# A change to a kernel

A Trainium2 kernel in Tile for eight cores. Each change is traced through the code before it is run; then its result is given, and at the end why.

## The inputs

From the reference program:

~~~python
kernel_name = 'mk_flamingo_gated_d1_seqx_r8_c419df'
~~~

The reference program's inputs, by name, type and shape, before any split over the cores:

~~~text
x: bfloat16 [8, 256, 128]
ctx_1024: bfloat16 [8, 512, 128]
g_xattn: bfloat16 [1]
g_ffn: bfloat16 [1]
L0_xattn_ln_gamma: bfloat16 [128]
L0_xattn_ln_beta: bfloat16 [128]
L0_xattn_w_q: bfloat16 [128, 1024]
L0_xattn_w_kv: bfloat16 [128, 2048]
L0_xattn_w_out: bfloat16 [1024, 128]
L0_xattn_b_out: bfloat16 [128]
L0_xattn_gate: bfloat16 [1]
L0_ffn_gate_w: bfloat16 [128, 8]
L0_ffn_w1: bfloat16 [8, 128, 512]
L0_ffn_w2: bfloat16 [8, 512, 128]
~~~

## The kernel

This version passes the check below.

~~~python
import math
from concourse import bass, mybir
from concourse.libnrt import PhysicalAddress, get_dma_mask_from_physical, logical_to_physical_core_id
_AX = ("core_a", "core_b", "hbm")
F32 = mybir.dt.float32
BF = mybir.dt.bfloat16
I32 = mybir.dt.int32
ACT = mybir.ActivationFunctionType
ALU = mybir.AluOpType
ENG = mybir.EngineType
X = mybir.AxisListType.X
def input_shard_spec():
    return {"x": (_AX, None, None), "ctx_1024": (_AX, None, None)}
def kernel(tc, ins, outs):
    nc = tc.nc
    out = outs[0]
    V, S, G, T = nc.vector, nc.scalar, nc.gpsimd, nc.tensor
    NP = 8
    CAP = 160.0
    EPS = 1e-5
    with (
        tc.manual_schedule(engines={ENG.PE, ENG.Activation, ENG.DVE}),
        tc.sbuf_pool(name="const", bufs=1) as cp,
        tc.sbuf_pool(name="work", bufs=3) as wp,
        tc.psum_pool(name="ps_j", bufs=4) as psj,
    ):
        S.preload_act_table_set("natural_log_exp_and_others")
        x_sb = cp.tile([128, 2, 128], BF, name="x_sb")
        ctx_sb = cp.tile([128, 4, 128], BF, name="ctx_sb")
        wqa = cp.tile([128, 256], BF, name="wqa")
        wqb = cp.tile([128, 768], BF, name="wqb")
        wka = cp.tile([128, 256], BF, name="wka")
        wkb = cp.tile([128, 768], BF, name="wkb")
        wv = cp.tile([128, 1024], BF, name="wv")
        wo = cp.tile([128, 8, 128], BF, name="wo")
        w1 = cp.tile([128, 8, 512], BF, name="w1")
        w2 = cp.tile([128, 8, 4, 128], BF, name="w2")
        gw = cp.tile([128, 8], BF, name="gw")
        gb = cp.tile([128, 2], BF, name="gb")
        bcol = cp.tile([128, 1], BF, name="bcol")
        gta = cp.tile([128, 2], BF, name="gta")
        gtf = cp.tile([128, 1], BF, name="gtf")
        nc.sync.dma_start(out=x_sb[:], in_=ins["x"][0].rearrange("(p q) d -> p q d", q=2))
        nc.scalar.dma_start(out=ctx_sb[:], in_=ins["ctx_1024"][0].rearrange("(p k) d -> p k d", k=4))
        nc.sync.dma_start(out=wka[:], in_=ins["L0_xattn_w_kv"][:, 0:256])
        nc.scalar.dma_start(out=gb[:, 0:1], in_=ins["L0_xattn_ln_gamma"][:].unsqueeze(1))
        nc.sync.dma_start(out=gb[:, 1:2], in_=ins["L0_xattn_ln_beta"][:].unsqueeze(1))
        nc.sync.dma_start(out=wqa[:], in_=ins["L0_xattn_w_q"][:, 0:256])
        nc.sync.dma_start(out=wv[:], in_=ins["L0_xattn_w_kv"][:, 1024:2048])
        nc.sync.dma_start(out=wkb[:], in_=ins["L0_xattn_w_kv"][:, 256:1024])
        nc.sync.dma_start(out=wqb[:], in_=ins["L0_xattn_w_q"][:, 256:1024])
        nc.sync.dma_start(out=wo[:], in_=ins["L0_xattn_w_out"].rearrange("(c p) d -> p c d", p=128))
        nc.sync.dma_start(out=w1[:], in_=ins["L0_ffn_w1"].rearrange("e d f -> d e f"))
        nc.sync.dma_start(out=w2[:], in_=ins["L0_ffn_w2"].rearrange("e (p c) d -> p e c d", c=4))
        ident = cp.tile([128, 128], BF, name="ident")
        tri = cp.tile([128, 128], BF, name="tri")
        ones = cp.tile([128, 256], BF, name="ones")
        onef = cp.tile([128, 1], F32, name="onef")
        gg = cp.tile([128, 18], BF, name="gg")
        gxg = cp.tile([128, 18], BF, name="gxg")
        gf = cp.tile([128, 9], F32, name="gf")
        gfx = cp.tile([128, 9], F32, name="gfx")
        bcc = cp.tile([128, 1], F32, name="bcc")
        bcb = cp.tile([128, 128], BF, name="bcb")
        warm = cp.tile([128, 512], BF, name="warm")
        wgt = cp.tile([128, 2, 8], F32, name="wgt")
        eps1 = cp.tile([128, 1], F32, name="eps1")
        eps2 = cp.tile([128, 1], F32, name="eps2")
        every = cp.tile([128, 8, 256], BF, name="every")
        allc = cp.tile([128, 8, 8], BF, name="allc")
        rmask = cp.tile([128, 8, 8], BF, name="rmask")
        vaug = cp.tile([128, 4, 16, 66], BF, name="vaug")
        V.memset(ones[:], 1.0)
        V.memset(warm[:], 0.0)
        V.memset(eps1[:], EPS)
        V.memset(eps2[:], EPS * EPS)
        V.memset(onef[:], 1.0)
        V.memset(vaug[:, :, :, 64:65], 1.0)
        V.memset(gf[:, 8:9], 1.0 / 128)
        G.dma_start(out=gta[:, 0:1], in_=ins["g_xattn"][:].partition_broadcast(128))
        G.dma_start(out=gta[:, 1:2], in_=ins["L0_xattn_gate"][:].partition_broadcast(128))
        G.affine_select(out=ident[:], in_=ones[:, 0:128], compare_op=ALU.is_equal, fill=0.0, base=0, pattern=[[-1, 128]], channel_multiplier=1)
        G.dma_start(out=bcol[:], in_=ins["L0_xattn_b_out"][:].unsqueeze(1))
        G.dma_start(out=gw[:], in_=ins["L0_ffn_gate_w"][:, :])
        G.dma_start(out=gtf[:], in_=ins["g_ffn"][:].partition_broadcast(128))
        pid = nc.partition_id()
        tabd = nc.inline_tensor(_rank_table(), name="rank_table")
        G.dma_start(out=rmask[:].rearrange("p r e -> p (r e)"), in_=tabd[bass.ds(pid, 1), :].rearrange("a b -> (a b)").partition_broadcast(128))
        def warmup(n, cols=512):
            d = psj.tile([128, 512], F32, name="wu", tag="pj")
            for i in range(n):
                T.matmul(d[:, 0:cols], ones[:, 0:128], warm[:, 0:cols], start=True, stop=True)
        warmup(5)
        ctxT = cp.tile([128, 512], BF, name="ctxT")
        tp = psj.tile([128, 4, 128], BF, name="tp", tag="pj")
        for k in range(4):
            T.transpose(tp[:, k, :], ctx_sb[:, k, :], ident[:])
        st = cp.tile([128, 2, 6], F32, name="st")
        mv = cp.tile([128, 2, 2], F32, name="mv")
        r1 = cp.tile([128, 2], F32, name="r1")
        xh = cp.tile([128, 2, 128], BF, name="xh")
        xc = cp.tile([128, 2, 128], BF, name="xc")
        for q in range(2):
            V.bn_stats(st[:, q, :], x_sb[:, q, :])
        for q in range(2):
            V.bn_aggr(mv[:, q, :], st[:, q, :])
        S.activation(r1[:], mv[:, :, 1], ACT.Ln, bias=eps2[:], scale=1.0 + EPS)
        S.activation(r1[:], r1[:], ACT.Exp, scale=-0.5)
        S.copy(ctxT[:], tp[:].rearrange("p a b -> p (a b)"))
        gbf = cp.tile([128, 2], F32, name="gbf")
        for q in range(2):
            V.tensor_scalar(xh[:, q, :], x_sb[:, q, :], mv[:, q, 0:1], r1[:, q:q + 1], op0=ALU.subtract, op1=ALU.mult)
        V.tensor_copy(gbf[:], gb[:])
        for q in range(2):
            G.tensor_scalar(xc[:, q, :], x_sb[:, q, :], mv[:, q, 0:1], None, op0=ALU.subtract)
        tga = cp.tile([128, 2], F32, name="tga")
        tgf = cp.tile([128, 1], F32, name="tgf")
        gx = cp.tile([128, 1], F32, name="gx")
        def tanh(dst, src):
            S.activation(dst[:], src[:], ACT.Exp, scale=2.0)
            S.activation(dst[:], dst[:], ACT.Ln, bias=onef[:])
            S.activation(dst[:], dst[:], ACT.Exp, scale=-1.0)
            G.tensor_scalar(dst[:], dst[:], -2.0, 1.0, op0=ALU.mult, op1=ALU.add)
        tanh(tga, gta)
        G.tensor_tensor(gx[:], tga[:, 0:1], tga[:, 1:2], op=ALU.mult)
        for q in range(2):
            ks = slice(q * 64, q * 64 + 64)
            G.affine_select(out=tri[ks].rearrange("p (a b) -> p a b", a=2), in_=ones[ks, 0:128].rearrange("p (a b) -> p a b", a=2), compare_op=ALU.is_ge, fill=0.0, base=-q, pattern=[[1, 2], [2, 64]], channel_multiplier=-2)
        G.iota(wgt[:], pattern=[[0, 2], [-1, 8]], base=8, channel_multiplier=0, allow_small_or_imprecise_dtypes=True)
        G.memset(allc[:], 0.0)
        wsa = cp.tile([128, 8, 64], F32, name="wsa")
        wsb = cp.tile([128, 8, 32], F32, name="wsb")
        woc = cp.tile([128, 8, 128], BF, name="woc")
        G.tensor_tensor(wsa[:], wo[:, :, 0:64], wo[:, :, 64:128], op=ALU.add)
        a, b, n = wsa, wsb, 32
        while n >= 1:
            G.tensor_tensor(b[:, :, 0:n], a[:, :, 0:n], a[:, :, n:2 * n], op=ALU.add)
            a, b, n = b, a, n // 2
        G.tensor_scalar(a[:, :, 0:1], a[:, :, 0:1], 1.0 / 128, None, op0=ALU.mult)
        wof = cp.tile([128, 8, 128], F32, name="wof")
        G.tensor_tensor(wof[:], wo[:], a[:, :, 0:1].to_broadcast([128, 8, 128]), op=ALU.subtract)
        G.tensor_scalar(woc[:], wof[:], gx[:], None, op0=ALU.mult)
        G.memset(every[:], 0.0)
        xT = cp.tile([128, 256], BF, name="xT")
        qT = cp.tile([128, NP, 256], BF, name="qT")
        kT = cp.tile([128, NP, 512], BF, name="kT")
        recall = cp.tile([128, NP, 2, 2, 1], F32, name="recall")
        aTall = cp.tile([128, NP, 2, 128], BF, name="aTall")
        x2 = cp.tile([128, 2, 128], F32, name="x2")
        xcT = cp.tile([128, 256], BF, name="xcT")
        xr = cp.tile([128, 256], BF, name="xr")
        woT = cp.tile([128, 8, 128], BF, name="woT")
        wgg = cp.tile([128, 8, 18], BF, name="wgg")
        pts, pvs, ats = {}, {}, {}
        def proj_k(p, ev=None):
            a = psj.tile([128, 512], F32, name="kq", tag="pj")
            w = wka[:, p * 128:(p + 1) * 128] if p < 2 else wkb[:, (p - 2) * 128:(p - 1) * 128]
            T.matmul(a[:], w, ctxT[:], start=True, stop=True)
            (ev or V.tensor_copy)(kT[:, p, :], a[:])
        def proj_q(p, n=2, ev=None):
            b = psj.tile([128, n, 256], F32, name="qq", tag="pj")
            for i in range(n):
                r = p + i
                w = wqa[:, r * 128:(r + 1) * 128] if r < 2 else wqb[:, (r - 2) * 128:(r - 1) * 128]
                T.matmul(b[:, i], w, xT[:], start=True, stop=True)
            (ev or V.tensor_copy)(qT[:, p:p + n, :], b[:])
        def proj_v(j, kk):
            a = psj.tile([128, 2, 4, 64], F32, name="vv", tag="pj")
            for i in range(2):
                k = kk * 2 + i
                T.matmul(a[:, i], ctxT[:, k * 128:(k + 1) * 128], wv[:, j * 256:j * 256 + 256], start=True, stop=True)
            V.tensor_copy(vaug[:, kk * 2:kk * 2 + 2, j * 4:j * 4 + 4, 0:64], a[:])
        with (
            tc.psum_pool(name="ps_s", bufs=2) as pss,
        ):
            def smm(p, kh):
                sc = pss.tile([128, 2, 2, 256], F32, name="sc", tag="sc")
                for i in range(2):
                    kc = kh * 2 + i
                    for h in range(2):
                        T.matmul(sc[:, h, i, :], kT[h * 64:h * 64 + 64, p, kc * 128:(kc + 1) * 128], qT[h * 64:h * 64 + 64, p, :], start=True, stop=True)
                pts[p, kh] = sc
            def sexp(p, kh):
                pt = wp.tile([128, 2, 2, 256], BF, name="pt", tag="pt", bufs=5)
                S.activation(pt[:], pts[p, kh][:], ACT.Exp, scale=0.125)
                pts[p, kh] = pt
            def pvmm(p, kh):
                if kh == 0:
                    pvs[p] = psj.tile([128, 2, 2, 65], F32, name="pv", tag="pj")
                pv, pt = pvs[p], pts[p, kh]
                for i in range(2):
                    kc = kh * 2 + i
                    for h in range(2):
                        for q in range(2):
                            first = kh == 0 and i == 0 and h == 0 and q == 0
                            T.matmul(pv[:, q, h, :], pt[:, h, i, q * 128:(q + 1) * 128], vaug[:, kc, 2 * p + h, 0:65], start=first, stop=(kc == 3), skip_group_check=True)
            def norm(p):
                pv = pvs[p]
                V.reciprocal(recall[:, p], pv[:, :, :, 64:65])
                at = wp.tile([128, 2, 2, 64], BF, name="at", tag="at")
                V.tensor_tensor(at[:], pv[:, :, :, 0:64], recall[:, p].to_broadcast([128, 2, 2, 64]), op=ALU.mult)
                ats[p] = at
            def outp(p, copy=True):
                at = ats[p]
                ta = psj.tile([128, 2, 128], BF, name="ta", tag="pj")
                for q in range(2):
                    T.transpose(ta[:, q, :], at[:, q, :, :].rearrange("p h d -> p (h d)"), ident[:])
                if copy:
                    V.tensor_copy(aTall[:, p], ta[:])
                ats[p] = ta
            def outT(opT, p):
                if p < 0:
                    for q in range(2):
                        T.matmul(opT[:].rearrange("p (h q j) -> p q h j", h=2, q=2)[:, q], xc[:, q, :], ident[:].rearrange("p (h j) -> p h j", h=2), start=(q == 0), stop=False, skip_group_check=True)
                else:
                    T.matmul(opT[:], woc[:, p, :], aTall[:, p].rearrange("p a b -> p (a b)"), start=False, stop=(p == NP - 1), skip_group_check=True)
            def evx(opT, q):
                S.activation(xcT[:, q * 128:(q + 1) * 128], opT[:, q * 128:(q + 1) * 128], ACT.Identity, bias=bcc[:])
            def logits(lg, p):
                for q in range(2):
                    if p < 0:
                        T.matmul(lg[:, q, :], bcb[:], gxg[:], start=(q == 0), stop=False, skip_group_check=True)
                        T.matmul(lg[:, q, :], xr[:, q * 128:(q + 1) * 128], gg[:], start=False, stop=False, skip_group_check=True)
                    else:
                        T.matmul(lg[:, q, :], aTall[:, p, q, :], wgg[:, p, :], start=False, stop=(p == NP - 1), skip_group_check=True)
            def small():
                gm = psj.tile([128, 9], F32, name="gm", tag="pj")
                T.matmul(gm[:, 0:8], ones[:, 0:128], gw[:], start=True, stop=True)
                T.matmul(gm[:, 8:9], ones[:, 0:128], bcol[:], start=True, stop=True)
                V.scalar_tensor_tensor(gf[:, 0:8], gm[:, 0:8], -1.0 / 128, gw[:], op0=ALU.mult, op1=ALU.add)
                V.scalar_tensor_tensor(bcc[:], gm[:, 8:9], -1.0 / 128, bcol[:], op0=ALU.mult, op1=ALU.add)
                G.tensor_copy(gg[:, 0:9], gf[:])
                G.tensor_tensor(gg[:, 9:18], gf[:], gg[:, 0:9], op=ALU.subtract)
                G.tensor_scalar(gfx[:], gf[:], gx[:], None, op0=ALU.mult)
                G.tensor_copy(gxg[:, 0:9], gfx[:])
                G.tensor_tensor(gxg[:, 9:18], gfx[:], gxg[:, 0:9], op=ALU.subtract)
                G.tensor_scalar(bcc[:], bcc[:], gx[:], None, op0=ALU.mult)
                G.tensor_copy(bcb[:], bcol[:].to_broadcast([128, 128]))
            warmup(1)
            tx = psj.tile([128, 2, 128], BF, name="tx", tag="pj")
            for q in range(2):
                T.transpose(tx[:, q, :], xh[:, q, :], ident[:])
            V.tensor_scalar(xT[:].rearrange("p (h q j) -> p q h j", h=2, q=2), tx[:].rearrange("p q (h j) -> p q h j", h=2), gbf[:, 0:1], gbf[:, 1:2], op0=ALU.mult, op1=ALU.add)
            proj_k(0, S.copy)
            txr = pss.tile([128, 2, 128], BF, name="txr", tag="sc")
            for q in range(2):
                T.transpose(txr[:, q, :], x_sb[:, q, :], ident[:])
            S.copy(xr[:].rearrange("p (h q j) -> p q h j", h=2, q=2), txr[:].rearrange("p q (h j) -> p q h j", h=2))
            proj_q(0, 1)
            proj_k(1, None)
            smm(0, 0)
            sexp(0, 0)
            proj_q(1, 1)
            proj_v(0, 0)
            smm(0, 1)
            sexp(0, 1)
            proj_v(0, 1)
            proj_k(2)
            small()
            def wot(i):
                tw = psj.tile([128, 4, 128], BF, name="tw", tag="pj")
                for c in range(4):
                    T.transpose(tw[:, c, :], wo[:, i * 4 + c, :], ident[:])
                V.tensor_copy(woT[:, i * 4:i * 4 + 4, :], tw[:])
            def wog():
                wp_ = psj.tile([128, 8, 18], F32, name="wp_", tag="pj")
                for c in range(8):
                    T.matmul(wp_[:, c, :], woT[:, c, :], gxg[:], start=(c == 0), stop=True, skip_group_check=True)
                wf = cp.tile([128, 8, 9], F32, name="wf")
                V.tensor_reduce(wf[:], wp_[:].rearrange("p c (h e) -> p c e h", h=2), axis=X, op=ALU.add)
                G.tensor_copy(wgg[:, :, 0:9], wf[:])
                G.tensor_tensor(wgg[:, :, 9:18], wf[:], wgg[:, :, 0:9], op=ALU.subtract)
            before = {1: [lambda: proj_k(4)], 2: [lambda: proj_k(5)], 3: [lambda: proj_k(6)], 4: [lambda: proj_k(7)], 5: [lambda: wot(0)], 6: [lambda: wot(1)]}
            after = {
                0: [lambda: proj_v(1, 0), lambda: proj_k(3), lambda: proj_q(3, 1, S.copy)],
                1: [lambda: proj_v(1, 1), lambda: proj_q(4, 1, S.copy)],
                2: [lambda: proj_v(2, 0), lambda: proj_q(5, 1, S.copy)],
                3: [lambda: proj_v(2, 1), lambda: proj_q(6, 1, S.copy)],
                4: [lambda: proj_v(3, 0), lambda: proj_q(7, 1)],
                5: [lambda: proj_v(3, 1)],
                6: [wog, lambda: tanh(tgf, gtf)],
            }
            for p in range(NP - 1):
                smm(p + 1, 0)
                sexp(p + 1, 0)
                smm(p + 1, 1)
                if p == 0:
                    proj_q(2, 1)
                sexp(p + 1, 1)
                if p > 0:
                    outp(p - 1)
                for f in before.get(p, []):
                    f()
                pvmm(p, 0)
                pvmm(p, 1)
                norm(p)
                for f in after.get(p, []):
                    f()
            p = NP - 1
            pvmm(p, 0)
            pvmm(p, 1)
            outp(p - 1, False)
            lg = psj.tile([128, 2, 18], F32, name="lg", tag="pj")
            g1 = cp.tile([128, NP * 4], F32, name="g1")
            g2 = cp.tile([128, NP * 4], F32, name="g2")
            good = cp.tile([128, 1], F32, name="good")
            ngood = cp.tile([1, 1], I32, name="ngood")
            rcf = recall[:].rearrange("p a b c d -> p (a b c d)")
            pv = pvs[p]
            V.reciprocal(recall[:, p], pv[:, :, :, 64:65])
            tas, tz = [], []
            for q in range(2):
                at = wp.tile([128, 2, 64], BF, name="at", tag="at")
                V.tensor_tensor(at[:], pv[:, q, :, 0:64], recall[:, p, q].to_broadcast([128, 2, 64]), op=ALU.mult)
                tas.append(at)
                if q == 0:
                    V.tensor_scalar(g1[:], rcf, 1e-30, None, op0=ALU.is_ge)
            S.copy(aTall[:, p - 1], ats[p - 1][:])
            opT = psj.tile([128, 256], F32, name="opT", tag="pj")
            for i in range(-1, 4):
                outT(opT, i)
            for q in range(2):
                ta = pss.tile([128, 128], BF, name="ta", tag="sc")
                T.transpose(ta[:], tas[q][:].rearrange("p h d -> p (h d)"), ident[:])
                tz.append(ta)
                outT(opT, 4 + q)
            V.scalar_tensor_tensor(g2[:], rcf, 1e30, g1[:], op0=ALU.is_le, op1=ALU.mult, accum_out=good[:])
            for q in range(2):
                V.tensor_copy(aTall[:, p, q], tz[q][:])
            gp = psj.tile([1, 1], F32, name="gp", tag="pj")
            T.matmul(gp[:], good[:], onef[:], start=True, stop=True)
            S.copy(ngood[:], gp[:])
            outT(opT, 6)
            outT(opT, p)
            evx(opT, 0)
            for i in range(-1, 3):
                logits(lg, i)
            flag = nc.values_load(ngood[:], min_val=0, max_val=128 * NP * 4, skip_runtime_bounds_check_because="the value is only compared, never used as an address")
            with tc.If(flag < 128 * NP * 4):
                _exact_attention(tc, nc, cp, pss, NP, qT, kT, vaug, ident, aTall)
                for i in range(-1, NP):
                    outT(opT, i)
                    if i < 3:
                        logits(lg, i)
                evx(opT, 0)
            evx(opT, 1)
        with (
            tc.psum_pool(name="ps_h", bufs=3) as psh,
            tc.psum_pool(name="ps_y", bufs=1) as psy,
        ):
            st2 = cp.tile([128, 2, 6], F32, name="st2")
            mv2 = cp.tile([128, 2, 2], F32, name="mv2")
            r2 = cp.tile([128, 2], F32, name="r2")
            lv = cp.tile([128, 2], F32, name="lv")
            lgs = cp.tile([128, 2, 9], F32, name="lgs")
            mx = cp.tile([128, 2, 1], F32, name="mx")
            ls = cp.tile([128, 2, 8], F32, name="ls")
            eq = cp.tile([128, 2, 8], F32, name="eq")
            m2 = cp.tile([128, 2, 1], F32, name="m2")
            oh = cp.tile([128, 2, 8], BF, name="oh")
            ohf = cp.tile([128, 2, 8], F32, name="ohf")
            xm = cp.tile([128, 8, 128], BF, name="xm")
            cnt = cp.tile([128, 8], BF, name="cnt")
            om = cp.tile([128, 8, 8], F32, name="om")
            off = cp.tile([128, 1, 8], F32, name="off")
            pe = cp.tile([128, 2, 8], F32, name="pe")
            pr = cp.tile([128, 2], F32, name="pr")
            rt = cp.tile([128, 2], F32, name="rt")
            rs = cp.tile([128, 2], F32, name="rs")
            lw = cp.tile([128, 2], F32, name="lw")
            ps_ = cp.tile([128, 2, 8], F32, name="ps_")
            pos = cp.tile([128, 2, 1], F32, name="pos")
            wt = cp.tile([128, 2], F32, name="wt")
            yacc = cp.tile([128, 1, 128], F32, name="yacc")
            y = cp.tile([128, 2, 128], BF, name="y")
            NS = 16
            DVE_RELU = (5, 7, 11)
            hbs, yps, yts = {}, {}, {}
            def mm1(h, s):
                q, e = divmod(s, 8)
                for c in range(4):
                    T.matmul(h[:, c, :], w1[:, e, c::4], xm[:, e, :] if q else xcT[:, 0:128], start=True, stop=True)
            def ffn1(s):
                h = psh.tile([128, 4, 128], F32, name="h", tag="h")
                mm1(h, s)
                hb = wp.tile([128, 4, 128], BF, name="hb", tag="hb", bufs=6)
                if s in DVE_RELU:
                    V.tensor_scalar_max(hb[:], h[:], 0.0)
                else:
                    S.activation(hb[:], h[:], ACT.Relu)
                hbs[s] = hb
            def ffn2(s):
                e = s % 8
                if s == 0:
                    yts[0] = psy.tile([128, 4, 128], F32, name="yp", tag="yp")
                elif s == 8:
                    yts[2] = psj.tile([128, 128], F32, name="yj", tag="pj")
                elif s == 4:
                    yts[1] = psj.tile([128, 4, 128], F32, name="yj", tag="pj")
                dst = yts[s // 4][:, s % 4, :] if s < 8 else yts[2][:]
                for c in range(4):
                    T.matmul(dst, hbs[s][:, c, :], w2[:, e, c, :], start=(c == 0 and s in (0, 4, 8)), stop=(c == 3), skip_group_check=True)
            def comb4(t, eng):
                z = wp.tile([128, 4, 128], BF, name="z", tag="z", bufs=3)
                q, b = divmod(t, 2)
                V.tensor_tensor(z[:], yts[t][:], ohf[:, q, b * 4:b * 4 + 4].unsqueeze(2).to_broadcast([128, 4, 128]), op=ALU.mult)
                eng.tensor_tensor(z[:, 0:2], z[:, 0:2], z[:, 2:4], op=ALU.add)
                eng.tensor_tensor(z[:, 0], z[:, 0], z[:, 1], op=ALU.add)
                return z
            tx2 = psj.tile([128, 2, 128], BF, name="tx2", tag="pj")
            ffn1(0)
            ffn1(1)
            for i in range(3, NP):
                logits(lg, i)
            for q in range(2):
                T.transpose(tx2[:, q, :], xcT[:, q * 128:(q + 1) * 128], ident[:])
            V.tensor_reduce(lgs[:], lg[:].rearrange("p q (h e) -> p q e h", h=2), axis=X, op=ALU.add)
            V.reduce_max(mx[:], lgs[:, :, 0:8], axis=X)
            V.tensor_tensor(ls[:], lgs[:, :, 0:8], mx[:].to_broadcast([128, 2, 8]), op=ALU.subtract)
            V.scalar_tensor_tensor(eq[:], ls[:], 0.0, wgt[:], op0=ALU.is_ge, op1=ALU.mult)
            V.reduce_max(m2[:], eq[:], axis=X)
            V.tensor_tensor(oh[:], wgt[:], m2[:].to_broadcast([128, 2, 8]), op=ALU.is_equal)
            V.bn_stats(st2[:, 0, :], tx2[:, 0, :])
            V.tensor_tensor(ohf[:], wgt[:], m2[:].to_broadcast([128, 2, 8]), op=ALU.is_equal)
            V.bn_stats(st2[:, 1, :], tx2[:, 1, :])
            V.bn_aggr(mv2[:, 0, :], st2[:, 0, :])
            V.bn_aggr(mv2[:, 1, :], st2[:, 1, :])
            ffn1(2)
            ffn2(0)
            ffn1(3)
            ffn2(1)
            ffn1(4)
            cn = psj.tile([128, 8], F32, name="cn", tag="pj")
            for q in range(2):
                T.matmul(cn[:], ones[:, 0:128], oh[:, q, :], start=(q == 0), stop=(q == 1))
            V.tensor_copy(cnt[:], cn[:])
            V.tensor_scalar(x2[:, 0, :], tx2[:, 0, :], lgs[:, 0, 8:9], None, op0=ALU.add)
            with tc.collective(replica_groups=[list(range(8))], shared_outs=[allc[:]], sems=1) as cc:
                inc = cc.remote_dma_broadcast_einops(allc[:], cnt[:], remote_sem=cc.sems[0], repeat="R p c -> S p R c")
                cc.wait_inc(cc.sems[0], inc, acquire=[allc[:]])
            ffn2(2)
            S.activation(lv[:], mv2[:, :, 1], ACT.Ln, bias=eps1[:])
            S.activation(r2[:], lv[:], ACT.Exp, scale=-0.5)
            G.tensor_scalar(rt[:], r2[:], tgf[:], None, op0=ALU.mult)
            ffn1(5)
            mks = []
            def masks(b):
                mk = psj.tile([128, 4, 128], F32, name="mk", tag="pj")
                for e in range(4):
                    T.matmul(mk[:, e, :], oh[:, 1, b * 4 + e:b * 4 + e + 1].to_broadcast([128, 128]), ident[:], start=(e == 0), stop=(e == 3), skip_group_check=True)
                mks.append(mk)
            def masked(b):
                V.tensor_tensor(xm[:, b * 4:b * 4 + 4, :], mks[b][:], xcT[:, 128:256].unsqueeze(1).to_broadcast([128, 4, 128]), op=ALU.mult)
            masks(0)
            ffn2(3)
            cu = psj.tile([128, 2, 8], F32, name="cu", tag="pj")
            for q in range(2):
                T.matmul(cu[:, q, :], tri[:], oh[:, q, :], start=(q == 0), stop=False, skip_group_check=True)
            T.matmul(cu[:, 1, :], ones[:, 0:128], oh[:, 0, :], start=False, stop=True, skip_group_check=True)
            ffn1(6)
            V.tensor_scalar(x2[:, 1, :], tx2[:, 1, :], lgs[:, 1, 8:9], None, op0=ALU.add)
            masked(0)
            for s in range(7, NS):
                ffn1(s)
                if s == 7:
                    masks(1)
                ffn2(s - 3)
                if s == 8:
                    for q in range(2):
                        S.activation(pe[:, q, :], ls[:, q, :], ACT.Exp, scale=r2[:, q:q + 1], accum_out=pr[:, q:q + 1])
                    masked(1)
                    z0 = comb4(0, G)
                    V.tensor_tensor(om[:], allc[:], rmask[:], op=ALU.mult)
                    V.tensor_reduce(off[:, 0, :], om[:].rearrange("p r e -> p e r"), axis=X, op=ALU.add)
                if s == 10:
                    z1 = comb4(1, G)
                    V.reciprocal(rs[:], pr[:])
                    V.tensor_tensor(ps_[:], cu[:], off[:].to_broadcast([128, 2, 8]), op=ALU.add)
                    V.tensor_tensor(lw[:], rs[:], rt[:], op=ALU.mult)
                    V.tensor_tensor(ps_[:], ps_[:], ohf[:], op=ALU.mult)
                    V.reduce_sum(pos[:], ps_[:], axis=X)
                    V.scalar_tensor_tensor(wt[:], pos[:, :, 0], CAP, lw[:], op0=ALU.is_le, op1=ALU.mult)
                    V.scalar_tensor_tensor(yacc[:, 0, :], z0[:, 0], wt[:, 0:1], x2[:, 0, :], op0=ALU.mult, op1=ALU.add)
                if s == 13:
                    V.scalar_tensor_tensor(y[:, 0, :], z1[:, 0], wt[:, 0:1], yacc[:, 0, :], op0=ALU.mult, op1=ALU.add)
            for s in range(NS - 3, NS):
                ffn2(s)
            V.scalar_tensor_tensor(y[:, 1, :], yts[2][:], wt[:, 1:2], x2[:, 1, :], op0=ALU.mult, op1=ALU.add)
        with tc.collective(replica_groups=[list(range(8))], shared_outs=[every[:]], sems=2) as cc:
            for hf in range(2):
                hs = slice(hf * 64, hf * 64 + 64)
                for arm in tc.SwitchCoreId([mybir.EngineType.Pool], n=128):
                    r = arm.logical % 8
                    dst = logical_to_physical_core_id(arm.logical - r)
                    pa = PhysicalAddress.from_phys(dst)
                    mask = get_dma_mask_from_physical(int(arm) % 128, dst)
                    for q in range(2):
                        cc.remote_dma(every[hs, r, q * 128:(q + 1) * 128], y[q * 64:q * 64 + 64, hf, :], remote_sem=cc.sems[hf], pid=pa.pnc, routing_id=pa.rid, dma_engine_mask=mask)
                    if r == 0:
                        total = 0
                        for rr in range(8):
                            src = logical_to_physical_core_id(arm.logical + rr)
                            total += 2 * bin(get_dma_mask_from_physical(src, dst)).count("1")
                        cc.wait_inc(cc.sems[hf], total, acquire=[every[hs]])
                nc.sync.dma_start(out=out[:, hf * 128:(hf + 1) * 128, :].rearrange("r (p q) d -> p r (q d)", q=2), in_=every[hs])
def _exact_attention(tc, nc, cp, pss, NP, qT, kT, vaug, ident, aTall):
    V, S, T = nc.vector, nc.scalar, nc.tensor
    kp = cp.tile([128, 512], BF, name="f_kp")
    qp = cp.tile([128, 256], BF, name="f_qp")
    vp = cp.tile([128, 4, 2, 66], BF, name="f_vp")
    at = cp.tile([128, 2, 2, 64], BF, name="f_at")
    mx = cp.tile([128, 1], F32, name="f_mx")
    rl = cp.tile([128, 1], F32, name="f_rl")
    pf = cp.tile([128, 4, 128], BF, name="f_pf")
    pT = cp.tile([128, 4, 128], BF, name="f_pT")
    with tc.For_i(0, NP) as i:
        V.tensor_copy(kp[:], kT[:, bass.ds(i, 1), :].rearrange("p a b -> p (a b)"))
        V.tensor_copy(qp[:], qT[:, bass.ds(i, 1), :].rearrange("p a b -> p (a b)"))
        V.tensor_copy(vp[:, :, :, 0:65], vaug[:, :, bass.ds(i * 2, 2), 0:65])
        for q in range(2):
            for h in range(2):
                hs = slice(h * 64, h * 64 + 64)
                sc = pss.tile([128, 512], F32, name="f_sc", tag="sc")
                T.matmul(sc[:], qp[hs, q * 128:(q + 1) * 128], kp[hs, :], start=True, stop=True)
                V.reduce_max(mx[:], sc[:], axis=X)
                V.tensor_scalar_mul(mx[:], mx[:], -0.125)
                S.activation(pf[:].rearrange("p a b -> p (a b)"), sc[:], ACT.Exp, bias=mx[:], scale=0.125)
                tp = pss.tile([128, 4, 128], BF, name="f_tp", tag="sc")
                for k in range(4):
                    T.transpose(tp[:, k, :], pf[:, k, :], ident[:])
                V.tensor_copy(pT[:], tp[:])
                pv = pss.tile([128, 65], F32, name="f_pv", tag="sc")
                for k in range(4):
                    T.matmul(pv[:], pT[:, k, :], vp[:, k, h, 0:65], start=(k == 0), stop=(k == 3))
                V.reciprocal(rl[:], pv[:, 64:65])
                V.tensor_scalar(at[:, q, h, :], pv[:, 0:64], rl[:], None, op0=ALU.mult)
        ta = pss.tile([128, 2, 128], BF, name="f_ta", tag="sc")
        for q in range(2):
            T.transpose(ta[:, q, :], at[:, q, :, :].rearrange("p h d -> p (h d)"), ident[:])
        V.tensor_copy(aTall[:, bass.ds(i, 1), :, :].rearrange("p a b c -> p (a b) c"), ta[:])
def _rank_table():
    import ml_dtypes
    import numpy as np
    t = np.zeros((8, 64), ml_dtypes.bfloat16)
    for r in range(8):
        t[r, : r * 8] = 1.0
    return t
~~~

## The check

Each version is built for the chip and then run in the instruction-level simulator with its race detector on. The run must end, and the outputs must be finite and agree with the reference within bounds. A version can fail by a data race, a semaphore race, a deadlock, NaN or inf, wrong values, a read of memory that it has not written, or a refusal by the build. The simulator fills memory that was never written with NaN and refuses most reads of bytes that still belong to an earlier tile. Tile gives a tile its slot at its first write; tiles of one tag take their slots in the order in which the code first writes them, while other ready work may be reordered; a deadlock over slots is found when the kernel is built.

## Change 1, to the kernel above

~~~diff
--- before.py
+++ after.py
@@ -374,7 +374,7 @@
             yacc = cp.tile([128, 1, 128], F32, name="yacc")
             y = cp.tile([128, 2, 128], BF, name="y")
             NS = 16
-            DVE_RELU = (5, 7, 11)
+            DVE_RELU = (6, 9)
             hbs, yps, yts = {}, {}, {}
             def mm1(h, s):
                 q, e = divmod(s, 8)
@@ -434,6 +434,16 @@
             for q in range(2):
                 T.matmul(cn[:], ones[:, 0:128], oh[:, q, :], start=(q == 0), stop=(q == 1))
             V.tensor_copy(cnt[:], cn[:])
+            mks = []
+            def masks(b):
+                mk = psj.tile([128, 4, 128], F32, name="mk", tag="pj")
+                for e in range(4):
+                    T.matmul(mk[:, e, :], oh[:, 1, b * 4 + e:b * 4 + e + 1].to_broadcast([128, 128]), ident[:], start=(e == 0), stop=(e == 3), skip_group_check=True)
+                mks.append(mk)
+            def masked(b):
+                V.tensor_tensor(xm[:, b * 4:b * 4 + 4, :], mks[b][:], xcT[:, 128:256].unsqueeze(1).to_broadcast([128, 4, 128]), op=ALU.mult)
+            masks(0)
+            masked(0)
             V.tensor_scalar(x2[:, 0, :], tx2[:, 0, :], lgs[:, 0, 8:9], None, op0=ALU.add)
             with tc.collective(replica_groups=[list(range(8))], shared_outs=[allc[:]], sems=1) as cc:
                 inc = cc.remote_dma_broadcast_einops(allc[:], cnt[:], remote_sem=cc.sems[0], repeat="R p c -> S p R c")
@@ -443,45 +453,35 @@
             S.activation(r2[:], lv[:], ACT.Exp, scale=-0.5)
             G.tensor_scalar(rt[:], r2[:], tgf[:], None, op0=ALU.mult)
             ffn1(5)
-            mks = []
-            def masks(b):
-                mk = psj.tile([128, 4, 128], F32, name="mk", tag="pj")
-                for e in range(4):
-                    T.matmul(mk[:, e, :], oh[:, 1, b * 4 + e:b * 4 + e + 1].to_broadcast([128, 128]), ident[:], start=(e == 0), stop=(e == 3), skip_group_check=True)
-                mks.append(mk)
-            def masked(b):
-                V.tensor_tensor(xm[:, b * 4:b * 4 + 4, :], mks[b][:], xcT[:, 128:256].unsqueeze(1).to_broadcast([128, 4, 128]), op=ALU.mult)
-            masks(0)
             ffn2(3)
             cu = psj.tile([128, 2, 8], F32, name="cu", tag="pj")
             for q in range(2):
                 T.matmul(cu[:, q, :], tri[:], oh[:, q, :], start=(q == 0), stop=False, skip_group_check=True)
             T.matmul(cu[:, 1, :], ones[:, 0:128], oh[:, 0, :], start=False, stop=True, skip_group_check=True)
             ffn1(6)
-            V.tensor_scalar(x2[:, 1, :], tx2[:, 1, :], lgs[:, 1, 8:9], None, op0=ALU.add)
-            masked(0)
             for s in range(7, NS):
                 ffn1(s)
                 if s == 7:
                     masks(1)
+                    masked(1)
+                    V.tensor_scalar(x2[:, 1, :], tx2[:, 1, :], lgs[:, 1, 8:9], None, op0=ALU.add)
                 ffn2(s - 3)
                 if s == 8:
                     for q in range(2):
                         S.activation(pe[:, q, :], ls[:, q, :], ACT.Exp, scale=r2[:, q:q + 1], accum_out=pr[:, q:q + 1])
-                    masked(1)
+                if s == 9:
                     z0 = comb4(0, G)
                     V.tensor_tensor(om[:], allc[:], rmask[:], op=ALU.mult)
+                    V.reciprocal(rs[:], pr[:])
                     V.tensor_reduce(off[:, 0, :], om[:].rearrange("p r e -> p e r"), axis=X, op=ALU.add)
-                if s == 10:
                     z1 = comb4(1, G)
-                    V.reciprocal(rs[:], pr[:])
                     V.tensor_tensor(ps_[:], cu[:], off[:].to_broadcast([128, 2, 8]), op=ALU.add)
                     V.tensor_tensor(lw[:], rs[:], rt[:], op=ALU.mult)
                     V.tensor_tensor(ps_[:], ps_[:], ohf[:], op=ALU.mult)
                     V.reduce_sum(pos[:], ps_[:], axis=X)
                     V.scalar_tensor_tensor(wt[:], pos[:, :, 0], CAP, lw[:], op0=ALU.is_le, op1=ALU.mult)
+                if s == 13:
                     V.scalar_tensor_tensor(yacc[:, 0, :], z0[:, 0], wt[:, 0:1], x2[:, 0, :], op0=ALU.mult, op1=ALU.add)
-                if s == 13:
                     V.scalar_tensor_tensor(y[:, 0, :], z1[:, 0], wt[:, 0:1], yacc[:, 0, :], op0=ALU.mult, op1=ALU.add)
             for s in range(NS - 3, NS):
                 ffn2(s)
~~~

### Trace

1. The diff, in order.
 - `DVE_RELU`: from `(5, 7, 11)` to `(6, 9)`. It decides which engine drains `h` (tag "h", 3 slots) into `hb` (6 slots).
 - `masks`/`masked` definitions, `masks(0)` and `masked(0)` move up behind `V.tensor_copy(cnt[:], cn[:])`. They touch tag "pj" (4 slots), `oh`, `xcT`, `xm[:, 0:4]`.
 - `masked(1)` and the `x2[:, 1, :]` add move to s == 7. They touch `mk1`, `xm[:, 4:8]`, `tx2`.
 - `z0`, `om`, `off`, `rs` move to s == 9 (`rs` from 10, the rest from 8).
 - `z1 = comb4(1, G)` and the `ps_`, `lw`, `pos`, `wt` chain move from s == 10 to s == 9. They read `yts[1]`, `cu`, `off`, `rt`.
 - `yacc` moves from s == 10 to s == 13.

2. ReLU engines. Does step 6 or 9 close a wait cycle? `h` of step 6 is written by `mm1(h, 6)` on PE. The DVE work just ahead of it includes `masked(0)` and `x2[:, 0, :]`, which need `masks(0)`, `xcT`, `tx2` and `lgs`, all earlier on PE, ScalarE or DVE. For s = 9, `mm1` reads `xm[:, 1, :]`, written by `masked(0)`. Neither points forward. Operands are PSUM in, SBUF out on VectorE, which the Trainium skill's PSUM page allows. On `hb`: at `ffn1(9)` the live steps are 5 to 9, because `ffn2(5)` is already issued on PE; five of six slots.

3. `masks(0)` and `masked(0)` earlier. Are their inputs written? `oh` is written before `cn`; `xcT[:, 128:256]` by `evx(opT, 1)` before this block; `ident` long before. The names `mks`, `masks`, `masked` are defined before use. `xm[:, 0:4]` is first read by `mm1(h, 8)`, well after. The `mk` operand is the only PSUM input of the multiply, so the one-PSUM-input limit holds.

4. Slots of "pj" in first-write order: `tx2`, `cn`, `mk0`, `cu`, `mk1`, `yj` (s = 4), `yj` (s = 8). At `mk0`: `lg` is finished by the `lgs` reduce, `opT` by `evx(opT, 1)`, so only `tx2` and `cn` remain. At `mk1`: `cn` ended with `cnt`, `mk0` with `masked(0)`; live are `tx2` and `cu`. At `yj` for step 4, first written by `ffn2(4)` in trip s = 7: live `tx2`, `cu`, `mk1`, and a fourth slot is free. At `ffn2(8)` in trip s = 11: `mk1` and `tx2` end on DVE in trip 7, whose DVE predecessors need only earlier work. No cycle over slots.

5. `masked(1)` at s == 7. Its `mks[1]` comes from `masks(1)` one line above. First reader of `xm[:, 4, :]` is `mm1(h, 12)`. Closed.

6. `comb4(0, G)` at s == 9. `yts[0]` needs `ffn2(0)` to `ffn2(3)`; `ffn2(3)` stands before the loop. `rs` reads `pr`, written at s == 8 through `accum_out`. `om` reads `allc` behind the collective's `acquire`. All have writers ahead.

7. `comb4(1, G)` at s == 9. Are all four slices of `yts[1]` written by then? The body runs `ffn1(s)`, then `ffn2(s - 3)`, then the `if` blocks for s == 8, 9 and 13. By trips:
 - s = 7: `ffn2(4)` makes the tile and writes `yts[1][:, 0, :]`.
 - s = 8: `ffn2(5)` writes slice 1.
 - s = 9: `ffn2(6)` writes slice 2, then `if s == 9:` runs.
 - s = 10: `ffn2(7)` writes slice 3.
 `comb4` reads `yts[t][:]`, the whole `[128, 4, 128]`, in `V.tensor_tensor(z[:], yts[t][:], ...)`. Slice 3, columns 384 to 511 of the bank, has no writer in this tile yet.

8. Can something else supply slice 3? The `start` of `ffn2(4)` clears written-bits over the bank but not data, by the Trainium skill's PSUM page, so it fills nothing. Nor can the tracker order the read behind `ffn2(7)`: that write is traced later, so it becomes a write after the read. The DVE stream also keeps code order under `manual_schedule`. The bank was used by earlier "pj" tiles, so the bytes belong to an old one. The multiply by `ohf` does not avoid the read.

9. Remaining moves: `z` has three slots and only `z0`, `z1` are made; both live to s == 13. `yacc` precedes its reader `y[:, 0, :]` there. `wt` is ready at s == 9. Nothing further appears.

10. Weighing: one fault, certain on every schedule, is `z1` reading slice 3 of `yts[1]` one trip before `ffn2(7)`. The simulator refuses most reads of bytes still held by an earlier tile, so the run should stop there, before any wrong value could be compared. Forecast: a read of unwritten or stale memory.

Verdict before the run: it reads memory that it has not written, or goes out of bounds (chance of passing: 3 in 100).

### Result

The version read memory that it had not written, or went out of bounds.

~~~text
concourse.bass_interp.WorkerFailure: Worker process crashed during simulation: 1 (exit code 1), 2 (exit code 1), 3 (exit code 1), 4 (exit code 1), 5 (exit code 1), 6 (exit code 1), 7 (exit code 1), 8 (exit code 1)
Worker 1 raised RuntimeError: Attempt to read data for psum tensor yj_1001 (id: 97) accessed memory that's potentially conflicting with
- mk_946 (line 439, id: 91)
(The other workers' errors are in this exception's `raised`, and on stderr.)
~~~

## Trying a fix

Step 7 found it. yj_1001 (id 97) is yts[1], read whole by comb4(1, G) at s == 9, before ffn2(7) writes slice 3. Those bytes still belong to mk_946 (id 91), an earlier "pj" tile of masks, likely masks(0). The read must follow ffn2(7), so it belongs at s == 10.

~~~diff
--- before.py
+++ after.py
@@ -475,5 +475,4 @@
                     V.reciprocal(rs[:], pr[:])
                     V.tensor_reduce(off[:, 0, :], om[:].rearrange("p r e -> p e r"), axis=X, op=ALU.add)
-                    z1 = comb4(1, G)
                     V.tensor_tensor(ps_[:], cu[:], off[:].to_broadcast([128, 2, 8]), op=ALU.add)
                     V.tensor_tensor(lw[:], rs[:], rt[:], op=ALU.mult)
@@ -481,4 +480,6 @@
                     V.reduce_sum(pos[:], ps_[:], axis=X)
                     V.scalar_tensor_tensor(wt[:], pos[:, :, 0], CAP, lw[:], op0=ALU.is_le, op1=ALU.mult)
+                if s == 10:
+                    z1 = comb4(1, G)
                 if s == 13:
                     V.scalar_tensor_tensor(yacc[:, 0, :], z0[:, 0], wt[:, 0:1], x2[:, 0, :], op0=ALU.mult, op1=ALU.add)
~~~

In trip 10, ffn2(7) is traced before the if blocks, so all four slices of yts[1] have writers ahead of comb4(1, G). z1 still precedes y[:, 0, :] at s == 13, and two z tiles fit three slots. At ffn2(8) the "pj" slots of tx2 and mk1 are released by trip 7 work, so no wait points forward. The moved weight chain reads only finished inputs. A hidden second fault is possible but none is visible. Chance of passing: 93 in 100.

The patched version passed the check.

The run confirms that, with `comb4(1, G)` at `s == 10`, the check passes; the patched version was not run on a chip. The patch cures the fault: the read now follows `ffn2(7)`. It gives up only the move of `z1` from trip 10 to trip 9. Moving the whole weight chain to trip 10 with `z1` would mend it too.

## Why change 1 failed

The rule comes from the check: most reads of bytes that still belong to an earlier tile are refused. Before the change, `z1` stood in `if s == 10:`, behind the `ffn2(s - 3)` that completes its tile. `z0` can stay at 9, since its tile is full before the loop.

A chip would be harmed too (not run): by the code, for first-half tokens routed to expert 7, `z1` would take stale mask values in place of that expert's output.

The trace in hindsight. The forecast was right, and by the real cause. Step 7 decided it, and step 8 ruled out another source for slice 3.

Step 2 miscounts in "the live steps are 5 to 9": in code order `ffn2(5)` stands before `ffn1(9)`, so only steps 6 to 9 still wait for their `ffn2`, four of six slots. Its conclusion holds.

Step 8's "keeps code order under `manual_schedule`" rests on unprinted builder behaviour. The first result confirms that the bytes belonged to an earlier tile, and the patched version clears the remaining moves, taken together, for this check.

To carry over. When a whole-tile read moves to an earlier trip of a software-pipelined loop, list which trip writes each slice of the tile and confirm that every slice is written, in code order, before the read.
